# A change to a kernel

A Trainium2 kernel in raw Bass. Each change is traced through the code before it is run; then its result is given, and at the end why.

## The inputs

The reference program's inputs, by name, type and shape:

~~~text
x: float32 [4, 256, 128]
ctx_1024: float32 [4, 512, 128]
mask_BxS2_bk0: bool [4, 512]
mask_BxSxS2_bk1: bool [4, 256, 512]
L0_xattn_Wq: float32 [128, 128]
L0_xattn_bq: float32 [128]
L0_xattn_Wkv: float32 [256, 128]
L0_xattn_bkv: float32 [256]
L0_xattn_qn_w: float32 [8]
L0_xattn_qn_b: float32 [8]
L0_xattn_kn_w: float32 [8]
L0_xattn_kn_b: float32 [8]
L0_xattn_Wo: float32 [128, 128]
L0_xattn_bo: float32 [128]
L0_ffn_Wq: float32 [128, 128]
L0_ffn_bq: float32 [128]
L0_ffn_Wk: float32 [128, 128]
L0_ffn_bk: float32 [128]
L0_ffn_Wv: float32 [128, 128]
L0_ffn_bv: float32 [128]
L0_ffn_Wo: float32 [128, 128]
L0_ffn_bo: float32 [128]
L0_ffn_gW: float32 [128, 8]
L0_ffn_gb: float32 [8]
L0_ffn_W1: float32 [8, 128, 256]
L0_ffn_b1: float32 [8, 256]
L0_ffn_W2: float32 [8, 256, 128]
L0_ffn_b2: float32 [8, 128]
L0_ffn_ln1_g: float32 [128]
L0_ffn_ln1_b: float32 [128]
L0_ffn_ln2_g: float32 [128]
L0_ffn_ln2_b: float32 [128]
L1_xattn_Wq: float32 [128, 16, 8]
L1_xattn_bq: float32 [16, 8]
L1_xattn_Wk: float32 [128, 16, 8]
L1_xattn_bk: float32 [16, 8]
L1_xattn_Wv: float32 [128, 16, 8]
L1_xattn_bv: float32 [16, 8]
L1_xattn_Wo: float32 [16, 8, 128]
L1_xattn_bo: float32 [128]
L1_ffn_w_router: float32 [128, 8]
L1_ffn_b_router: float32 [8]
L1_ffn_w1: float32 [8, 128, 512]
L1_ffn_b1: float32 [8, 512]
L1_ffn_w2: float32 [8, 512, 128]
L1_ffn_b2: float32 [8, 128]
~~~

## The kernel

This version passes the check below. Parts that the changes do not touch are left out, as marked.

~~~python
import concourse.bass as bass
from concourse import mybir
from contextlib import ExitStack
F32 = mybir.dt.float32
BF16 = mybir.dt.bfloat16
U8 = mybir.dt.uint8
U32 = mybir.dt.uint32
ALU = mybir.AluOpType
ACT = mybir.ActivationFunctionType
AX = mybir.AxisListType
P = 128
B, SQ, SK, D = 4, 256, 512, 128
H, DH = 16, 8
TOK = B * SQ
NT = TOK // P
HU = 4
UPB = H // HU
UNITS = B * UPB
QT = SQ // P
E = 8
CH = 512
QPART = (0, 0, 0, 1, 1, 2)
KPART = (0, 1, 2, 0, 1, 0)
K_RUNS = ((0, 3), (3, 2), (5, 1))
ROW_MASK, ROW_MAX = 64, 96
KROWS = ROW_MAX + 1
VW = 32
MASKED = -(2.0 ** 99)
LOWEST = -3.0e38
ISQ = DH ** -0.5
class Phase:
    def __init__(self, name, nk, sem, qk_norm, mask):
        self.name, self.nk, self.qk_norm, self.mask = name, nk, qk_norm, mask
        self.kw = nk * P
        kc = B * self.kw // CH
        jobs = []
        for c in range(kc):
            jobs.append(("k", c))
            if c < TOK // CH:
                jobs.append(("q", c))
        self.jobs = jobs
        self.vt = B * nk
        s = lambda what: sem(f"{name}_{what}")
        self.w_loaded = s("w_loaded")
        self.proj_ready = s("proj_ready")
        self.u_ready = qk_norm and s("u_ready")
        self.cent_ready = qk_norm and s("cent_ready")
        self.sq_ready = qk_norm and s("sq_ready")
        self.var_ready = qk_norm and s("var_ready")
        self.sd_ready = qk_norm and s("sd_ready")
        self.full_ready = s("full_ready")
        self.hi_ready = s("hi_ready")
        self.rest_ready = s("rest_ready")
        self.mid_ready = s("mid_ready")
        self.parts_ready = s("parts_ready")
        self.kept = [s(f"kept{r}") for r in range(2)]
        self.placed = s("placed")
        self.maskrow_placed = mask != "full" and s("maskrow_placed")
        self.v_ps = s("v_ps")
        self.v_ready = s("v_ready")
        self.v_masked = mask == "key" and s("v_masked")
        self.vcur_ready = s("vcur_ready")
        self.max_ps = s("max_ps")
        self.max_done = s("max_done")
        self.max_row = s("max_row")
        self.max_placed = [s(f"max_placed{r}") for r in range(2)]
        self.st_ps = s("st_ps")
        self.exp_done = s("exp_done")
        self.pv_done = s("pv_done")
        self.o_ready = s("o_ready")
        self.ot_ps = s("ot_ps")
        self.rd_ready = s("rd_ready")
        self.norm_done = s("norm_done")
        self.att_ps = s("att_ps")
        self.att_ready = s("att_ready")
        self.out_ps = s("out_ps")
        self.out_done = s("out_done")
def batches(a, j):
    kind, c = a.jobs[j]
    w = a.kw if kind == "k" else SQ
    return range(c * CH // w, (c + 1) * CH // w), w
def kept_total(a, j):
    return sum(16 * len(batches(a, i)[0]) for i in range(j % 2, j + 1, 2))
def placed_total(a):
    return sum(16 * len(batches(a, j)[0]) * len(K_RUNS if a.jobs[j][0] == "k" else QPART)
               for j in range(len(a.jobs)))
class NormSemaphores:
    def __init__(self, sem):
        self.var_ready = sem("norm_var_ready")
        self.sd_ready = sem("norm_sd_ready")
        self.done = sem("norm_done")
        self.t_ps = sem("norm_t_ps")
        self.t_ready = sem("norm_t_ready")
class Norm:
    def __init__(self, i, halves_before, tiles_before, shared):
        self.i, self.half0, self.tile0 = i, halves_before, tiles_before
        self.var_ready, self.sd_ready, self.done = shared.var_ready, shared.sd_ready, shared.done
        self.t_ps, self.t_ready = shared.t_ps, shared.t_ready
class GateSemaphores:
    def __init__(self, sem):
        self.logit_ps = sem("gate_logit_ps")
        self.shifted = sem("gate_shifted")
        self.gate_exp = sem("gate_exp")
        self.weight_ready = sem("gate_weight_ready")
        self.wt_ps = sem("gate_wt_ps")
        self.wt_ready = sem("gate_wt_ready")
        self.b2_ps = sem("gate_b2_ps")
        self.acc_ready = sem("gate_acc_ready")
class Moe:
    def __init__(self, i, ft, sem, gates, act, topk):
        self.i, self.ft, self.act, self.topk, self.gates = i, ft, act, topk, gates
        s = lambda what: sem(f"moe{i}_{what}")
        self.small_loaded = s("small_loaded")
        self.w_loaded = [s(f"w_loaded{r}") for r in range(2)]
        self.up_ps = s("up_ps")
        self.hid_ready = s("hid_ready")
        self.down_ps = s("down_ps")
        self.down_done = s("down_done")
def build(nc, I, out):
    ctx = ExitStack()
    with ctx:
        sb = lambda name, shape, dt=F32: ctx.enter_context(nc.sbuf_tensor(name, shape, dt))
        sem = lambda name: ctx.enter_context(nc.semaphore(name))
        PS = ctx.enter_context(nc.psum_tensor("PS", [P, 8, CH], F32))
        Kop = sb("Kop", [P, B * H, SK], BF16)
        Qop = sb("Qop", [P, B * H, SQ], BF16)
        Kself = Kop[:].rearrange("p a (c k) -> p (a c) k", k=SQ)[:, 0:B * H, :]
        scratch = sb("scratch", [P, 16 * CH])
        X = sb("X", [P, NT, D])
        XN = sb("XN", [P, NT, D])
        XB = sb("XB", [P, NT, D])
# ... lines 132 to 134 left out
        parts = sb("parts", [P, 2, 3, CH], BF16)
        Vall = sb("Vall", [P, B * H, 4, DH + 1])
        Vcur = sb("Vcur", [P, 2, 4, HU, VW])
        mqk = sb("mqk", [P, B * QT, SK], BF16)
        mkq = sb("mkq", [P, B * 2, 2 * SQ], BF16)
        osb = sb("osb", [P, 2, SQ])
        mst = sb("mst", [P, 2, 32], BF16)
        mtr = sb("mtr", [P, 2, 32], BF16)
        ident = sb("ident", [P, P])
        identb = sb("identb", [P, P], BF16)
# ... lines 145 to 165 left out
        W = {}
# ... lines 167 to 184 left out
        prob = scratch[:].rearrange("p (r c) -> p r c", r=2)
# ... lines 186 to 190 left out
        pool_rows = sem("pool_rows")
# ... lines 192 to 198 left out
        A = [Phase("ax", 4, sem, True, "key"), Phase("as", 2, sem, False, None),
# ... lines 200 to 203 left out
        N = [Norm(i, 2 * (i - (i > 3)), NT * i + (i > 2), norms) for i in range(6)]
        gate_sems = GateSemaphores(sem)
        M = [Moe(0, 2, sem, gate_sems, ACT.Relu, 2), Moe(1, 4, sem, gate_sems, ACT.Gelu, 1)]
        identb_ready = sem("identb_ready")
        mqk_ready = sem("mqk_ready")
        bcast = lambda ap, n: ap.partition_broadcast(n)
        kept_q = nc.dram_tensor("kept_q", (B, 3 * DH, H, SQ), BF16, kind="Internal").ap()
        kept_k = {nk: nc.dram_tensor(f"kept_k{nk}", (B, 3 * DH, H, nk * P), BF16, kind="Internal").ap()
# ... lines 212 to 214 left out
        def _(sp):
# ... lines 216 to 236 left out
            def place_parts(a):
                def place(j):
                    sp.wait_ge(a.kept[j % 2], kept_total(a, j))
                    k = a.jobs[j][0] == "k"
                    op = (Kop if a.nk == 4 else Kself) if k else Qop
                    back = (kept_k[a.nk] if k else kept_q)
                    for b in batches(a, j)[0]:
                        for first, n in (K_RUNS if k else [(t, 1) for t in range(len(QPART))]):
                            part = (KPART if k else QPART)[first]
                            sp.dma_start(op[first * DH:(first + n) * DH, b * H:(b + 1) * H, :],
                                         back[b, part * DH:(part + n) * DH, :, :]).then_inc(a.placed, 16)
                for j, (kind, c) in enumerate(a.jobs):
# ... lines 249 to 251 left out
                    for i, b in enumerate(bs):
                        sp.dma_start(back[b].rearrange("(s d) h t -> (d h) s t", s=3),
                                     parts[:, j % 2, :, i * w:(i + 1) * w]).then_inc(a.kept[j % 2], 16)
                    if j:
                        place(j - 1)
                place(len(a.jobs) - 1)
            def place_max(a, u, par, half):
                sp.wait_ge(a.max_row, u + 1)
                for g in range(4):
                    dst = Qop[ROW_MAX:ROW_MAX + 1, bass.ds(u * HU, HU), :].rearrange(
                        "o h (q g j) -> o (h q) g j", q=QT, g=4)[:, :, g, :]
                    sp.dma_start(dst, mtr[32 * g:32 * g + HU * QT, par, :]).then_inc(a.max_placed[par], 16)
            def attention(a):
                if a.mask == "key":
                    sp.wait_ge(maskrow_ready, 1)
                    for h in range(H):
                        sp.dma_start(
                            Kop[ROW_MASK:ROW_MASK + 1, :, :].rearrange("o (b h) k -> o b h k", h=H)[:, :, h, :],
                            maskrow.rearrange("o (b k) -> o b k", b=B)).then_inc(a.maskrow_placed, 16)
                place_parts(a)
                place_max(a, 0, 0, 0)
                place_max(a, 1, 1, 0)
                with sp.Fori(1, UNITS // 2) as k:
                    place_max(a, 2 * k, 0, k)
                    place_max(a, 2 * k + 1, 1, k)
            def experts(i, m):
                def load(e, slot, name):
                    w = m.ft * P
                    sp.dma_start(w1s[:, slot, 0:w + m.ft], I[f"w1{i}"][bass.ds(e, 1), :, :].rearrange("e p f -> p (e f)")).then_inc(m.w_loaded[slot], 16)
                    sp.dma_start(w2s[:, slot, 0:w], I[f"w2{i}"][bass.ds(e, 1), :, :].rearrange("e p f -> p (e f)")).then_inc(m.w_loaded[slot], 16)
                load(0, 0, "")
                load(1, 1, "")
                with sp.Fori(1, E // 2) as k:
                    sp.wait_ge(m.down_ps, (2 * k - 1) * NT)
                    load(2 * k, 0, "")
                    sp.wait_ge(m.down_ps, 2 * k * NT)
                    load(2 * k + 1, 1, "")
            attention(A[0])
            sp.wait_ge(A[0].pv_done, UNITS)
            sp.dma_start(mkq_raw, I["mask1_kq"]).then_inc(masks_loaded, 16)
            sp.wait_ge(zerorow_ready, 1)
            for h in range(H):
                sp.dma_start(
                    Kop[ROW_MASK:ROW_MASK + 1, :, :].rearrange("o (b h) k -> o b h k", h=H)[:, :, h, :],
                    zrow.rearrange("o (b k) -> o b k", b=B)).then_inc(A[1].maskrow_placed, 16)
            attention(A[1])
            sp.wait_ge(A[1].pv_done, UNITS)
            experts(0, M[0])
            sp.wait_ge(M[0].down_ps, E * NT)
            attention(A[2])
            sp.wait_ge(A[2].pv_done, UNITS)
            experts(1, M[1])
            sp.wait_ge(M[1].down_done, E * NT)
            sp.dma_start(out.rearrange("(t p) d -> p t d", p=P), XB[:]).then_inc(stored, 16)
            sp.wait_ge(stored, 16)
        @block.gpsimd
        def _(pool):
            nc.gpsimd.memset(Qop[32:64, :, :].bitcast(F32), 0.0).then_inc(pool_rows, 1)
            pool.wait_ge(pool_rows, 1)
            nc.gpsimd.memset(Qop[64:96, :, :], 1.0).then_inc(pool_rows, 1)
            pool.wait_ge(pool_rows, 2)
            nc.gpsimd.memset(Kop[96:128, 0:32, :], -1.0).then_inc(pool_rows, 1)
            pool.wait_ge(pool_rows, 3)
            nc.gpsimd.memset(Vcur[:], 0.0)
            nc.gpsimd.memset(mst[:], 0.0)
            nc.gpsimd.memset(eps6[:], 1e-6)
            nc.gpsimd.memset(zrow, 0.0).then_inc(zerorow_ready, 1)
            for e in range(E):
                nc.gpsimd.memset(iota[:, e:e + 1], float(e))
            nc.gpsimd.memset(Vall[:], 1.0).then_inc(pool_const, 1)
            pool.wait_ge(masks_loaded, 16 * 3)
            nc.gpsimd.tensor_scalar(mqk[:], mraw, MASKED, None,
                                    ALU.mult).then_inc(mqk_ready, 1)
            def stage(a, u, par, first=False):
                if not first:
                    pool.wait_ge(a.pv_done, u - 1)
                src = Vall[:, bass.ds(u * HU, HU), 0:a.nk, :].rearrange("p h k d -> p k h d")
                last = nc.gpsimd.tensor_copy(Vcur[:, par, 0:a.nk, :, 0:DH + 1], src)
                last.then_inc(a.vcur_ready, 1)
            for a in A:
                if a.mask == "key":
                    pool.wait_ge(a.v_ready, a.vt)
                    pool.wait_ge(dve_const, 1)
                    for t in range(a.vt):
                        b, k = divmod(t, a.nk)
                        v = Vall[:, b * H:(b + 1) * H, k, :]
                        nc.gpsimd.tensor_scalar(v, v, keep[:, t:t + 1], None, ALU.mult).then_inc(a.v_masked, 1)
                    pool.wait_ge(a.v_masked, a.vt)
                else:
                    pool.wait_ge(a.v_ready, a.vt)
                stage(a, 0, 0, True)
                stage(a, 1, 1, True)
                with pool.Fori(1, UNITS // 2) as k:
                    stage(a, 2 * k, 0)
                    stage(a, 2 * k + 1, 1)
                if a.mask == "key":
                    pool.wait_ge(a.vcur_ready, UNITS)
                    nc.gpsimd.memset(Vall[:], 1.0).then_inc(pool_const, 1)
        @block.scalar
        def _(act):
            def norm_sd(n):
                act.wait_ge(n.var_ready, n.i + 1)
                nc.scalar.activation(sd[:], veps[:], ACT.Sqrt).then_inc(n.sd_ready, 1)
            def norm_transposed(n):
                for half in range(2):
                    act.wait_ge(n.t_ps, n.half0 + half + 1)
                    nc.scalar.copy(xT[:, half * CH:(half + 1) * CH], PS[:, 6 + half, :]).then_inc(n.t_ready, 1)
            def prepare(a):
                nj = len(a.jobs)
                if a.qk_norm:
                    act.wait_ge(pool_const, 1)
                    for j in range(nj):
                        act.wait_ge(a.cent_ready, j + 1)
                        nc.scalar.copy(cbuf[:, j, :], PS[:, j, :])
                        nc.scalar.activation(ubuf[:, j, :], PS[:, j, :], ACT.Square).then_inc(a.sq_ready, 1)
                    for j in range(nj):
                        act.wait_ge(a.var_ready, j + 1)
                        nc.scalar.activation(ubuf[:, j, :], PS[:, j, :], ACT.Sqrt, bias=eps6[:]).then_inc(a.sd_ready, 1)
                for j in range(nj):
                    r = j % 2
                    act.wait_ge(a.full_ready, j + 1)
                    if j >= 2:
                        act.wait_ge(a.kept[r], kept_total(a, j - 2))
                    nc.scalar.copy(parts[:, r, 0, :], ubuf[:, j, :]).then_inc(a.hi_ready, 1)
                    act.wait_ge(a.rest_ready, j + 1)
                    nc.scalar.copy(parts[:, r, 1, :], rbuf[:, r, :]).then_inc(a.mid_ready, 1)
            def exps(a, u, par, first=False):
                if not first:
                    act.wait_ge(a.pv_done, u - 1)
                for i in range(a.nk):
                    act.wait_ge(a.st_ps, u * a.nk + i + 1)
                    bank = 2 + 2 * (i % 2)
                    nc.scalar.activation(prob[:, par, i * 2 * CH:(i + 1) * 2 * CH],
                                         PS[:, bank:bank + 2, :], ACT.Exp).then_inc(a.exp_done, 1)
            def evacuate(a, u, par, first=False):
                act.wait_ge(a.pv_done, u + 1)
                if not first:
                    act.wait_ge(a.ot_ps, u - 1)
                nc.scalar.copy(osb[:, par, :], PS[:, 6, 0:SQ]).then_inc(a.o_ready, 1)
            def attention(i, a):
                exps(a, 0, 0, True)
                exps(a, 1, 1, True)
                evacuate(a, 0, 0, True)
                exps(a, 2, 0)
                evacuate(a, 1, 1, True)
                with act.Fori(1, UNITS // 2 - 1) as k:
                    exps(a, 2 * k + 1, 1)
                    evacuate(a, 2 * k, 0)
                    exps(a, 2 * k + 2, 0)
                    evacuate(a, 2 * k + 1, 1)
                exps(a, UNITS - 1, 1)
                evacuate(a, UNITS - 2, 0)
                evacuate(a, UNITS - 1, 1)
                for half in range(2):
                    act.wait_ge(a.att_ps, half + 1)
                    nc.scalar.mul(xT[:, half * CH:(half + 1) * CH], PS[:, half, :],
                                  ISQ if i == 2 else 1.0).then_inc(a.att_ready, 1)
            def gates(m):
                act.wait_ge(m.gates.shifted, m.i + 1)
                nc.scalar.activation(gl[1][:], gl[0][:], ACT.Exp).then_inc(m.gates.gate_exp, 1)
                act.wait_ge(m.gates.wt_ps, m.i + 1)
                nc.scalar.copy(wT[:].rearrange("e (a c) -> e a c", a=2), PS[0:E, 1:3, :]).then_inc(m.gates.wt_ready, 1)
            def experts(i, m):
                def hidden(e, j, n0):
                    c = j % 2
                    if n0 is not None:
                        act.wait_ge(m.down_ps, n0)
                    for f in range(m.ft):
                        act.wait_ge(m.up_ps, (e * 2 + c) * m.ft + f + 1)
                        bank = (j * m.ft + f) % 4
                        nc.scalar.activation(hid[:, c, f, :], PS[:, bank, :], m.act,
                                             bias=w1s[:, j // 2, m.ft * P + f:m.ft * P + f + 1]).then_inc(m.hid_ready, 1)
# ... lines 424 to 454 left out
        def _(dve):
            steps = [0]
            def link(ins):
                steps[0] += 1
                ins.then_inc(dve_step, 1)
                dve.wait_ge(dve_step, steps[0])
            def count(ins):
                steps[0] += 1
                ins.then_inc(dve_step, 1)
            def sync():
                dve.wait_ge(dve_step, steps[0])
            V = nc.vector
            def over_tiles(t):
                return t[:].unsqueeze(1).to_broadcast([P, NT, D])
# ... lines 469 to 504 left out
            def split(a, j):
                r = j % 2
                dve.wait_ge(a.hi_ready, j + 1)
                V.tensor_tensor(rbuf[:, r, :], ubuf[:, j, :], parts[:, r, 0, :],
                                ALU.subtract).then_inc(a.rest_ready, 1)
                dve.wait_ge(a.mid_ready, j + 1)
                V.tensor_tensor(parts[:, r, 2, :], rbuf[:, r, :], parts[:, r, 1, :],
                                ALU.subtract).then_inc(a.parts_ready, 1)
            def values(i, a):
                if i == 0:
                    dve.wait_ge(pool_const, 1)
                if i == 1:
                    dve.wait_ge(pool_const, 2)
                for t in range(a.vt):
                    b, k = divmod(t, a.nk)
                    if t % 4 == 0:
                        dve.wait_ge(a.v_ps, t // 4 + 1)
                    V.tensor_tensor(Vall[:, b * H:(b + 1) * H, k, 0:DH],
                                    PS[:, 6 + t // 4 % 2, t % 4 * D:(t % 4 + 1) * D].rearrange("p (h d) -> p h d", d=DH),
                                    W[f"bv{i}"][:].rearrange("p (h d) -> p h d", d=DH), ALU.add).then_inc(a.v_ready, 1)
            def maxima(a, u, par, first=False):
                if not first:
                    dve.wait_ge(a.max_row, u - 1)
                for s in range(2 * a.nk):
                    dve.wait_ge(a.max_ps, u * 2 * a.nk + s + 1)
                    if a.nk == 4:
                        V.tensor_reduce(mst[:, par, s:s + 1], PS[:, s % 2, :], AX.X, ALU.max).then_inc(a.max_done, 1)
                    else:
                        hp, q = divmod(s, 2)
                        V.tensor_reduce(mst[:, par, 4 * hp + q:4 * hp + q + 3:2],
                                        PS[:, s % 2, :].rearrange("p (h k) -> p h k", h=2), AX.X,
                                        ALU.max).then_inc(a.max_done, 1)
                dve.wait_ge(a.max_done, (u + 1) * 2 * a.nk)
                if not first:
                    dve.wait_ge(a.max_placed[par], (u - par) * 32)
                V.transpose(mtr[:, par, :], mst[:, par, :]).then_inc(a.max_row, 1)
            def normalise(a, u, par, first=False):
                dve.wait_ge(a.ot_ps, u + 1)
                o = PS[:, 7, :].rearrange("p (r q h c) -> p r q h c", r=2, q=QT, h=HU)[:, 0]
                rd = rden[:, par, :].rearrange("p (q h) -> p q h", q=QT)
                V.reciprocal(rd, o[:, :, :, DH]).then_inc(a.rd_ready, 1)
                dve.wait_ge(a.rd_ready, u + 1)
                dst = att[:, bass.ds(u // UPB, 1), :, bass.ds(u % UPB * HU * DH, HU * DH)].rearrange(
                    "p b q (h d) -> p (b q) h d", h=HU)
                V.tensor_tensor(dst, o[:, :, :, 0:DH],
                                rd.unsqueeze(3).to_broadcast([P, QT, HU, DH]), ALU.mult).then_inc(a.norm_done, 1)
            def attention(i, a):
                maxima(a, 0, 0, True)
                maxima(a, 1, 1, True)
                maxima(a, 2, 0)
                maxima(a, 3, 1)
                maxima(a, 4, 0)
                if i == 0:
                    dve.wait_ge(mqk_ready, 1)
                normalise(a, 0, 0)
                with dve.Fori(1, UNITS // 2 - 2) as k:
                    maxima(a, 2 * k + 3, 1)
                    normalise(a, 2 * k - 1, 1)
                    maxima(a, 2 * k + 4, 0)
                    normalise(a, 2 * k, 0)
                maxima(a, UNITS - 1, 1)
                for u in range(UNITS - 5, UNITS):
                    normalise(a, u, u % 2)
            def project_out(i, a, res, dst):
                for t in range(NT):
                    dve.wait_ge(a.out_ps, t // 4 + 1)
                    V.tensor_tensor(dst[:, t, :], PS[:, 2 + t // 4, t % 4 * D:(t % 4 + 1) * D], res[:, t, :],
                                    ALU.add).then_inc(a.out_done, 1)
                dve.wait_ge(a.out_done, NT)
            def gates(i, m, res):
# ... lines 575 to 604 left out
                V.tensor_tensor(XB[:], PS[:, 3:5, :].rearrange("p a (t d) -> p (a t) d", d=D), res[:],
                                ALU.add).then_inc(m.gates.acc_ready, 1)
                dve.wait_ge(m.gates.acc_ready, m.i + 1)
            def experts(i, m):
                def add(e, first=False):
                    for t in range(NT):
                        n = e * NT + t
                        dve.wait_ge(m.down_ps, n + 1)
                        if not first:
                            dve.wait_ge(m.down_done, n + 1 - NT)
                        V.scalar_tensor_tensor(XB[:, t, :], PS[:, 4 + t % 4, 0:D],
                                               gw_[:, t, bass.ds(e, 1)], XB[:, t, :],
                                               ALU.mult, ALU.add).then_inc(m.down_done, 1)
                add(0, True)
                with dve.Fori(1, E) as e:
                    add(e)
                dve.wait_ge(m.down_done, E * NT)
            dve.wait_ge(masks_loaded, 16 * 3)
            V.memset(Kop[32:64, :, :].bitcast(F32), 0.0)
            V.memset(Kop[64:96, :, :].bitcast(F32), 0.0)
            V.memset(Kop[96:128, 32:64, :], -1.0)
            V.tensor_copy(keep[:], keepraw[:]).then_inc(dve_const, 1)
            link(V.tensor_copy(maskrow, maskrow_raw))
            V.tensor_scalar(maskrow, maskrow, 1.0, -MASKED, ALU.subtract, ALU.mult).then_inc(maskrow_ready, 1)
# ... lines 629 to 668 left out
        def _(pe):
            mm = nc.tensor.matmul
            def norm_transpose(n, extra=0):
                pe.wait_ge(const_loaded, 16 * 8)
                for half in range(2):
                    pe.wait_ge(n.done, n.tile0 + 4 * half + 4)
                    if extra:
                        pe.wait_ge(n.done, n.tile0 + NT + extra)
                    for t in range(4 * half, 4 * half + 4):
                        last = nc.tensor.transpose(PS[:, 6 + half, t % 4 * P:(t % 4 + 1) * P], XN[:, t, :], ident[:])
                    last.then_inc(n.t_ps, 1)
            def prepare(i, a, n):
                pe.wait_ge(a.w_loaded, 16 * 8)
                pe.wait_ge(ctx_loaded, 16)
                for j, (kind, c) in enumerate(a.jobs):
                    src = xT if kind == "q" else a.src
                    if j == 0 or src is xT:
                        pe.wait_ge(n.t_ready, n.half0 + 2)
                    mm(PS[:, j, :], W[f"{kind}{i}"][:], src[:, c * CH:(c + 1) * CH], start=True, stop=True).then_inc(a.proj_ready, 1)
                if a.qk_norm:
                    for j in range(len(a.jobs)):
                        pe.wait_ge(a.u_ready, j + 1)
                        mm(PS[:, j, :], cmat[:], ubuf[:, j, :], start=True, stop=True).then_inc(a.cent_ready, 1)
                    for j in range(len(a.jobs)):
                        pe.wait_ge(a.sq_ready, j + 1)
                        mm(PS[:, j, :], gmat[:], ubuf[:, j, :], start=True, stop=True).then_inc(a.var_ready, 1)
                for t in range(a.vt):
                    if t % 4 == 0 and t >= 8:
                        pe.wait_ge(a.v_ready, t - 4)
                    last = mm(PS[:, 6 + t // 4 % 2, t % 4 * D:(t % 4 + 1) * D], a.src[:, t * P:(t + 1) * P],
                              W[f"v{i}"][:], start=True, stop=True)
                    if t % 4 == 3:
                        last.then_inc(a.v_ps, 1)
            def max_slot(a, u, s, par, first=False):
                n = u * 2 * a.nk + s
                if not (first and s < 2):
                    pe.wait_ge(a.max_done, n - 1)
                if a.nk == 4:
                    h, q = divmod(s, 2)
                    full = a.mask == "full"
                    if full:
                        mm(PS[:, s % 2, :], identb[:], mqk[:, bass.ds(u // UPB * QT + q, 1), :].rearrange("p o k -> p (o k)"),
                           start=True, stop=False)
                    last = mm(PS[:, s % 2, :], Qop[0:ROW_MAX, bass.ds(u * HU + h, 1), q * P:(q + 1) * P].rearrange("p o q -> p (o q)"),
                              Kop[0:ROW_MAX, bass.ds(u * HU + h, 1), :].rearrange("p o k -> p (o k)"), start=not full, stop=True)
                else:
                    hp, q = divmod(s, 2)
                    for i in range(2):
                        h = 2 * hp + i
                        last = mm(PS[:, s % 2, i * SQ:(i + 1) * SQ],
                                  Qop[0:ROW_MAX, bass.ds(u * HU + h, 1), q * P:(q + 1) * P].rearrange("p o q -> p (o q)"),
                                  Kself[0:ROW_MAX, bass.ds(u * HU + h, 1), :].rearrange("p o k -> p (o k)"), start=True, stop=True)
                last.then_inc(a.max_ps, 1)
            def score_slot(a, u, s, par, first=False):
                n = u * a.nk + s
                if not (first and s < 2):
                    pe.wait_ge(a.exp_done, n - 1)
                for half in range(2):
                    bank = 2 + 2 * (s % 2) + half
                    if a.mask == "full":
                        mm(PS[:, bank, :], identb[:], mkq[:, bass.ds(u // UPB * 2 + half, 1), :].rearrange("p o k -> p (o k)"),
                           start=True, stop=False, skip_group_check=True)
                    for kk in range(2):
                        if a.nk == 4:
                            h, kt, K = s, 2 * half + kk, Kop
                        else:
                            h, kt, K = 2 * s + half, kk, Kself
                        last = mm(PS[:, bank, kk * SQ:(kk + 1) * SQ],
                                  K[0:KROWS, bass.ds(u * HU + h, 1), kt * P:(kt + 1) * P].rearrange("p o k -> p (o k)"),
                                  Qop[0:KROWS, bass.ds(u * HU + h, 1), :].rearrange("p o q -> p (o q)"),
                                  start=a.mask != "full", stop=True, skip_group_check=True)
                last.then_inc(a.st_ps, 1)
            def value_tile(a, u, par, kt):
                for h in range(HU):
                    last = mm(PS[32 * h:32 * h + 32, 6, 0:SQ], Vcur[:, par, kt, h, :],
                              prob[:, par, (h * a.nk + kt) * SQ:(h * a.nk + kt + 1) * SQ],
                              start=kt == 0, stop=kt == a.nk - 1)
                if kt == a.nk - 1:
                    last.then_inc(a.pv_done, 1)
            def to_tokens(a, u, par, first=False):
                pe.wait_ge(a.o_ready, u + 1)
                if not first:
                    pe.wait_ge(a.norm_done, u)
                for q in range(QT):
                    last = nc.tensor.transpose(PS[:, 7, q * P:(q + 1) * P], osb[:, par, q * P:(q + 1) * P], ident[:])
                last.then_inc(a.ot_ps, 1)
            def step(a, u, par, half, maxes=True, scores=True, values=True, tokens=True, first=False, ftok=False):
                if scores:
                    pe.wait_ge(a.max_placed[par], half * 64 + 64)
                if tokens:
                    to_tokens(a, u - 2, par, ftok)
                for i in range(a.nk):
                    if maxes:
                        max_slot(a, u + 2, 2 * i, par)
                        max_slot(a, u + 2, 2 * i + 1, par)
                    if scores:
                        score_slot(a, u, i, par, first)
                    if values:
                        if i == 0:
                            pe.wait_ge(a.exp_done, u * a.nk)
                            pe.wait_ge(a.vcur_ready, u)
                            if not first_values(u):
                                pe.wait_ge(a.o_ready, u - 1)
                        value_tile(a, u - 1, 1 - par, i)
            def first_values(u):
                return isinstance(u, int) and u == 1
            def attention(i, a):
                pe.wait_ge(a.placed, placed_total(a))
                if i < 2:
                    pe.wait_ge(a.maskrow_placed, 16 * H)
                pe.wait_ge(a.v_ready, a.vt)
                if i == 1:
                    pe.wait_ge(mkq_ready, 1)
                if a.mask == "full":
                    pe.wait_ge(mqk_ready, 1)
                for u in range(2):
                    for s in range(2 * a.nk):
                        max_slot(a, u, s, u % 2, first=u == 0)
                step(a, 0, 0, 0, values=False, tokens=False, first=True)
                step(a, 1, 1, 0, tokens=False)
                step(a, 2, 0, 1, ftok=True)
                with pe.Fori(1, UNITS // 2 - 2) as k:
                    step(a, 2 * k + 1, 1, k)
                    step(a, 2 * k + 2, 0, k + 1)
                step(a, UNITS - 3, 1, UNITS // 2 - 2)
                step(a, UNITS - 2, 0, UNITS // 2 - 1, maxes=False)
                step(a, UNITS - 1, 1, UNITS // 2 - 1, maxes=False)
                step(a, UNITS, 0, 0, maxes=False, scores=False)
                to_tokens(a, UNITS - 1, 1)
                pe.wait_ge(a.norm_done, UNITS)
                for half in range(2):
                    for t in range(4 * half, 4 * half + 4):
                        last = nc.tensor.transpose(PS[:, half, t % 4 * P:(t % 4 + 1) * P], att[:, t // QT, t % QT, :], ident[:])
                    last.then_inc(a.att_ps, 1)
                for t in range(NT):
                    if t % 4 == 0:
                        pe.wait_ge(a.att_ready, t // 4 + 1)
                    last = mm(PS[:, 2 + t // 4, t % 4 * D:(t % 4 + 1) * D], xT[:, t * P:(t + 1) * P], W[f"o{i}"][:],
                       start=True, stop=True)
                    if t % 4 == 3:
                        last.then_inc(a.out_ps, 1)
# ... lines 810 to 825 left out
                def up(e, j, first=False):
                    c = j % 2
                    if c == 0:
                        pe.wait_ge(m.w_loaded[j // 2], (e - j // 2) * 16 + 32)
                    for f in range(m.ft):
                        n = (e * 2 + c) * m.ft + f
                        if not (first and c * m.ft + f < 4):
                            pe.wait_ge(m.hid_ready, n - 3)
                        mm(PS[:, (j * m.ft + f) % 4, :], w1s[:, j // 2, f * P:(f + 1) * P],
                           xT[:, c * CH:(c + 1) * CH], start=True, stop=True).then_inc(m.up_ps, 1)
                def down(e, j, first=False):
                    c = j % 2
                    pe.wait_ge(m.hid_ready, (e * 2 + c + 1) * m.ft)
                    for t in range(4):
                        n = e * NT + 4 * c + t
                        if not (first and c == 0):
                            pe.wait_ge(m.down_done, n - 3)
                        for f in range(m.ft):
                            last = mm(PS[:, 4 + t, 0:D], hid[:, c, f, t * P:(t + 1) * P],
                                      w2s[:, j // 2, f * D:(f + 1) * D], start=f == 0, stop=f == m.ft - 1)
                        last.then_inc(m.down_ps, 1)
# ... lines 847 to 879 left out
def kernel(**inputs):
# ... lines 881 to 884 left out
    rows = lambda a: np.ascontiguousarray(a)
# ... lines 886 to 894 left out
    def up(w, b, ft):
        return rows(np.concatenate([w, b.reshape(E, ft, P).transpose(0, 2, 1)], 2))
    def down(w, ft):
        return rows(w.reshape(E, ft, P, D).transpose(0, 2, 1, 3).reshape(E, P, ft * D))
    a = {
# ... lines 900 to 902 left out
        "mask0_col": rows(m0.reshape(B * SK // P, P).T),
        "mask1_qk": rows(m1.reshape(B * QT, P, SK).transpose(1, 0, 2)),
        "mask1_kq": rows(m1.reshape(B, SQ, SK // P, P).transpose(3, 0, 2, 1).reshape(P, B * 2, 2 * SQ)),
        "ident": np.eye(P, dtype=np.float32), "cmat": centre, "gmat": mean,
        "lnw": rows(np.stack([heads(g[x0 + n]) for n in ("qn_w", "qn_b", "kn_w", "kn_b")], 1)),
        "wq0": by_dim(g[x0 + "Wq"].T), "wk0": by_dim(Wkv[:D].T), "wv0": rows(Wkv[D:].T), "wo0": rows(g[x0 + "Wo"].T),
        "bq0": col(by_dim(g[x0 + "bq"])), "bk0": col(by_dim(bkv[:D])), "bv0": rows(bkv[D:]), "bo0": g[x0 + "bo"],
# ... lines 910 to 917 left out
        "gateW1": g[f1 + "w_router"], "gateB1": g[f1 + "b_router"], "b21": g[f1 + "b2"],
        "w11": up(g[f1 + "w1"], g[f1 + "b1"], 4), "w21": down(g[f1 + "w2"], 4),
    }
    nc = bacc.Bacc("TRN2", target_bir_lowering=False, num_devices=1, dynamic_dma_scratch_size=4096)
    aps = {n: nc.dram_tensor("in_" + n, v.shape, mybir.dt.from_np(v.dtype), kind="ExternalInput").ap()
           for n, v in a.items()}
    out = nc.dram_tensor("out", (TOK, D), F32, kind="ExternalOutput").ap()
# ... lines 925 to 928 left out
~~~

## The check

Each version is built for the chip and then run in the instruction-level simulator with its race detector on. The run must end, and the outputs must be finite and agree with the reference within bounds. A version can fail by a data race, a semaphore race, a deadlock, NaN or inf, wrong values, a read of memory that it has not written, or a refusal by the build. The simulator fills memory that was never written with NaN and refuses most reads of bytes that still belong to an earlier tile.

## Change 1, to the kernel above

~~~diff
--- before.py
+++ after.py
@@ -27,6 +27,8 @@
 VW = 32
 MASKED = -(2.0 ** 99)
 LOWEST = -3.0e38
+ONES_PAIR = 1.0019378662109375
+MINUS_ONES_PAIR = -1.0058441162109375
 ISQ = DH ** -0.5
 class Phase:
     def __init__(self, name, nk, sem, qk_norm, mask):
@@ -60,8 +62,11 @@
         self.v_ready = s("v_ready")
         self.v_masked = mask == "key" and s("v_masked")
         self.vcur_ready = s("vcur_ready")
+        self.mcur_ready = mask == "full" and s("mcur_ready")
         self.max_ps = s("max_ps")
         self.max_done = s("max_done")
+        self.max_half = mask == "full" and s("max_half")
+        self.max_col = mask == "full" and s("max_col")
         self.max_row = s("max_row")
         self.max_placed = [s(f"max_placed{r}") for r in range(2)]
         self.st_ps = s("st_ps")
@@ -138,6 +143,10 @@
         mqk = sb("mqk", [P, B * QT, SK], BF16)
         mkq = sb("mkq", [P, B * 2, 2 * SQ], BF16)
         osb = sb("osb", [P, 2, SQ])
+        mcur = sb("mcur", [P, 2, QT, SK], BF16)
+        junk = parts[:].rearrange("p r s c -> p (r s) c")
+        mstf = sb("mstf", [P, 2, 32])
+        gate = sb("gate", [P, 2, 4])
         mst = sb("mst", [P, 2, 32], BF16)
         mtr = sb("mtr", [P, 2, 32], BF16)
         ident = sb("ident", [P, P])
@@ -263,6 +272,10 @@
                     sp.dma_start(dst, mtr[32 * g:32 * g + HU * QT, par, :]).then_inc(a.max_placed[par], 16)
             def attention(a):
                 if a.mask == "key":
+                    sp.wait_ge(pool_rows, B + 1)
+                    for half in range(2):
+                        sp.dma_start(Kop[ROW_MAX:ROW_MAX + 1, half * 32:(half + 1) * 32, :].rearrange("o a k -> o (a k)").bitcast(F32),
+                                     I["minus_ones"]).then_inc(a.maskrow_placed, 16)
                     sp.wait_ge(maskrow_ready, 1)
                     for h in range(H):
                         sp.dma_start(
@@ -306,12 +319,9 @@
             sp.wait_ge(stored, 16)
         @block.gpsimd
         def _(pool):
-            nc.gpsimd.memset(Qop[32:64, :, :].bitcast(F32), 0.0).then_inc(pool_rows, 1)
-            pool.wait_ge(pool_rows, 1)
-            nc.gpsimd.memset(Qop[64:96, :, :], 1.0).then_inc(pool_rows, 1)
-            pool.wait_ge(pool_rows, 2)
-            nc.gpsimd.memset(Kop[96:128, 0:32, :], -1.0).then_inc(pool_rows, 1)
-            pool.wait_ge(pool_rows, 3)
+            for b in range(B):
+                nc.gpsimd.memset(Kop[:, b * H:(b + 1) * H, :].bitcast(F32), 0.0).then_inc(pool_rows, 1)
+            nc.gpsimd.memset(Qop[:].bitcast(F32), ONES_PAIR).then_inc(pool_rows, 1)
             nc.gpsimd.memset(Vcur[:], 0.0)
             nc.gpsimd.memset(mst[:], 0.0)
             nc.gpsimd.memset(eps6[:], 1e-6)
@@ -328,6 +338,11 @@
                 src = Vall[:, bass.ds(u * HU, HU), 0:a.nk, :].rearrange("p h k d -> p k h d")
                 last = nc.gpsimd.tensor_copy(Vcur[:, par, 0:a.nk, :, 0:DH + 1], src)
                 last.then_inc(a.vcur_ready, 1)
+            def stage_mask(a, u, par, first=False):
+                if a.mask == "full":
+                    if not first:
+                        pool.wait_ge(a.max_row, u - 1)
+                    nc.gpsimd.tensor_copy(mcur[:, par, :, :], mqk[:, bass.ds(u // UPB * QT, QT), :]).then_inc(a.mcur_ready, 1)
             for a in A:
                 if a.mask == "key":
                     pool.wait_ge(a.v_ready, a.vt)
@@ -339,11 +354,19 @@
                     pool.wait_ge(a.v_masked, a.vt)
                 else:
                     pool.wait_ge(a.v_ready, a.vt)
+                stage_mask(a, 0, 0, True)
+                stage_mask(a, 1, 1, True)
                 stage(a, 0, 0, True)
                 stage(a, 1, 1, True)
-                with pool.Fori(1, UNITS // 2) as k:
+                stage_mask(a, 2, 0)
+                stage_mask(a, 3, 1)
+                with pool.Fori(1, UNITS // 2 - 1) as k:
                     stage(a, 2 * k, 0)
+                    stage_mask(a, 2 * k + 2, 0)
                     stage(a, 2 * k + 1, 1)
+                    stage_mask(a, 2 * k + 3, 1)
+                stage(a, UNITS - 2, 0)
+                stage(a, UNITS - 1, 1)
                 if a.mask == "key":
                     pool.wait_ge(a.vcur_ready, UNITS)
                     nc.gpsimd.memset(Vall[:], 1.0).then_inc(pool_const, 1)
@@ -378,11 +401,10 @@
             def exps(a, u, par, first=False):
                 if not first:
                     act.wait_ge(a.pv_done, u - 1)
-                for i in range(a.nk):
-                    act.wait_ge(a.st_ps, u * a.nk + i + 1)
-                    bank = 2 + 2 * (i % 2)
-                    nc.scalar.activation(prob[:, par, i * 2 * CH:(i + 1) * 2 * CH],
-                                         PS[:, bank:bank + 2, :], ACT.Exp).then_inc(a.exp_done, 1)
+                for s in range(2 * a.nk):
+                    act.wait_ge(a.st_ps, u * 2 * a.nk + s + 1)
+                    nc.scalar.activation(prob[:, par, s * CH:(s + 1) * CH], PS[:, 4 + s % 2, :],
+                                         ACT.Exp).then_inc(a.exp_done, 1)
             def evacuate(a, u, par, first=False):
                 act.wait_ge(a.pv_done, u + 1)
                 if not first:
@@ -525,16 +547,31 @@
             def maxima(a, u, par, first=False):
                 if not first:
                     dve.wait_ge(a.max_row, u - 1)
-                for s in range(2 * a.nk):
-                    dve.wait_ge(a.max_ps, u * 2 * a.nk + s + 1)
-                    if a.nk == 4:
-                        V.tensor_reduce(mst[:, par, s:s + 1], PS[:, s % 2, :], AX.X, ALU.max).then_inc(a.max_done, 1)
-                    else:
-                        hp, q = divmod(s, 2)
-                        V.tensor_reduce(mst[:, par, 4 * hp + q:4 * hp + q + 3:2],
-                                        PS[:, s % 2, :].rearrange("p (h k) -> p h k", h=2), AX.X,
-                                        ALU.max).then_inc(a.max_done, 1)
-                dve.wait_ge(a.max_done, (u + 1) * 2 * a.nk)
+                if a.mask == "full":
+                    dve.wait_ge(a.mcur_ready, u + 1)
+                    dve.wait_ge(mqk_ready, 1)
+                    for s in range(2 * a.nk):
+                        if s % 2 == 0:
+                            dve.wait_ge(a.max_ps, u * 2 * a.nk + s + 2)
+                            V.memset(gate[:, par, s // 2:s // 2 + 1], 0.0)
+                        V.tensor_tensor_reduce(out=junk[:, s % 4, :], in0=PS[:, s % 4, :], in1=mcur[:, par, s % 2, :],
+                                               scale=1.0, scalar=LOWEST, op0=ALU.add, op1=ALU.max,
+                                               accum_out=mstf[:, par, s:s + 1]).then_inc(
+                                                   a.max_done if s % 2 else a.max_half, 1)
+                    dve.wait_ge(a.max_done, (u + 1) * a.nk)
+                    V.tensor_copy(mst[:, par, 0:2 * a.nk], mstf[:, par, 0:2 * a.nk]).then_inc(a.max_col, 1)
+                    dve.wait_ge(a.max_col, u + 1)
+                else:
+                    for p in range(a.nk):
+                        dve.wait_ge(a.max_ps, u * 2 * a.nk + 2 * p + 2)
+                        banks = PS[:, p % 2 * 2:p % 2 * 2 + 2, :]
+                        if a.nk == 4:
+                            V.tensor_reduce(mst[:, par, 2 * p:2 * p + 2], banks, AX.X, ALU.max).then_inc(a.max_done, 1)
+                        else:
+                            V.tensor_reduce(mst[:, par, 4 * p:4 * p + 4].rearrange("p (i q) -> p q i", q=2),
+                                            banks.rearrange("p q (i k) -> p q i k", i=2), AX.X,
+                                            ALU.max).then_inc(a.max_done, 1)
+                    dve.wait_ge(a.max_done, (u + 1) * a.nk)
                 if not first:
                     dve.wait_ge(a.max_placed[par], (u - par) * 32)
                 V.transpose(mtr[:, par, :], mst[:, par, :]).then_inc(a.max_row, 1)
@@ -620,9 +657,6 @@
                     add(e)
                 dve.wait_ge(m.down_done, E * NT)
             dve.wait_ge(masks_loaded, 16 * 3)
-            V.memset(Kop[32:64, :, :].bitcast(F32), 0.0)
-            V.memset(Kop[64:96, :, :].bitcast(F32), 0.0)
-            V.memset(Kop[96:128, 32:64, :], -1.0)
             V.tensor_copy(keep[:], keepraw[:]).then_inc(dve_const, 1)
             link(V.tensor_copy(maskrow, maskrow_raw))
             V.tensor_scalar(maskrow, maskrow, 1.0, -MASKED, ALU.subtract, ALU.mult).then_inc(maskrow_ready, 1)
@@ -699,44 +733,36 @@
                               W[f"v{i}"][:], start=True, stop=True)
                     if t % 4 == 3:
                         last.then_inc(a.v_ps, 1)
-            def max_slot(a, u, s, par, first=False):
+            def max_slot(a, u, s, first=False):
+                n = u * 2 * a.nk + s
+                if s % 2 == 0 and not (first and s < 4):
+                    pe.wait_ge(a.max_done, u * a.nk + s // 2 - 1)
+                bank = s % 4
+                hp, q = divmod(s, 2)
+                if a.nk == 4:
+                    last = mm(PS[:, bank, :], unit_head(Qop, u, hp, ROW_MAX, q * P, P),
+                              unit_head(Kop, u, hp, ROW_MAX, 0, SK), start=True, stop=True)
+                else:
+                    for i in range(2):
+                        last = mm(PS[:, bank, i * SQ:(i + 1) * SQ], unit_head(Qop, u, 2 * hp + i, ROW_MAX, q * P, P),
+                                  unit_head(Kself, u, 2 * hp + i, ROW_MAX, 0, SQ), start=True, stop=True)
+                last.then_inc(a.max_ps, 1)
+            def unit_head(op, u, h, rows, first, n):
+                return op[0:rows, bass.ds(u * HU + h, 1), first:first + n].rearrange("p o c -> p (o c)")
+            def score_slot(a, u, s, first=False):
                 n = u * 2 * a.nk + s
                 if not (first and s < 2):
-                    pe.wait_ge(a.max_done, n - 1)
-                if a.nk == 4:
-                    h, q = divmod(s, 2)
-                    full = a.mask == "full"
-                    if full:
-                        mm(PS[:, s % 2, :], identb[:], mqk[:, bass.ds(u // UPB * QT + q, 1), :].rearrange("p o k -> p (o k)"),
-                           start=True, stop=False)
-                    last = mm(PS[:, s % 2, :], Qop[0:ROW_MAX, bass.ds(u * HU + h, 1), q * P:(q + 1) * P].rearrange("p o q -> p (o q)"),
-                              Kop[0:ROW_MAX, bass.ds(u * HU + h, 1), :].rearrange("p o k -> p (o k)"), start=not full, stop=True)
-                else:
-                    hp, q = divmod(s, 2)
-                    for i in range(2):
-                        h = 2 * hp + i
-                        last = mm(PS[:, s % 2, i * SQ:(i + 1) * SQ],
-                                  Qop[0:ROW_MAX, bass.ds(u * HU + h, 1), q * P:(q + 1) * P].rearrange("p o q -> p (o q)"),
-                                  Kself[0:ROW_MAX, bass.ds(u * HU + h, 1), :].rearrange("p o k -> p (o k)"), start=True, stop=True)
-                last.then_inc(a.max_ps, 1)
-            def score_slot(a, u, s, par, first=False):
-                n = u * a.nk + s
-                if not (first and s < 2):
                     pe.wait_ge(a.exp_done, n - 1)
-                for half in range(2):
-                    bank = 2 + 2 * (s % 2) + half
-                    if a.mask == "full":
-                        mm(PS[:, bank, :], identb[:], mkq[:, bass.ds(u // UPB * 2 + half, 1), :].rearrange("p o k -> p (o k)"),
-                           start=True, stop=False, skip_group_check=True)
-                    for kk in range(2):
-                        if a.nk == 4:
-                            h, kt, K = s, 2 * half + kk, Kop
-                        else:
-                            h, kt, K = 2 * s + half, kk, Kself
-                        last = mm(PS[:, bank, kk * SQ:(kk + 1) * SQ],
-                                  K[0:KROWS, bass.ds(u * HU + h, 1), kt * P:(kt + 1) * P].rearrange("p o k -> p (o k)"),
-                                  Qop[0:KROWS, bass.ds(u * HU + h, 1), :].rearrange("p o q -> p (o q)"),
-                                  start=a.mask != "full", stop=True, skip_group_check=True)
+                bank = 4 + s % 2
+                h, kt0 = divmod(2 * s, a.nk)
+                K = Kop if a.nk == 4 else Kself
+                if a.mask == "full":
+                    mm(PS[:, bank, :], identb[:], mkq[:, bass.ds(u // UPB * 2 + s % 2, 1), :].rearrange("p o k -> p (o k)"),
+                       start=True, stop=False, skip_group_check=True)
+                for kk in range(2):
+                    last = mm(PS[:, bank, kk * SQ:(kk + 1) * SQ],
+                              unit_head(K, u, h, KROWS, (kt0 + kk) * P, P), unit_head(Qop, u, h, KROWS, 0, SQ),
+                              start=a.mask != "full", stop=True, skip_group_check=True)
                 last.then_inc(a.st_ps, 1)
             def value_tile(a, u, par, kt):
                 for h in range(HU):
@@ -758,14 +784,14 @@
                 if tokens:
                     to_tokens(a, u - 2, par, ftok)
                 for i in range(a.nk):
-                    if maxes:
-                        max_slot(a, u + 2, 2 * i, par)
-                        max_slot(a, u + 2, 2 * i + 1, par)
-                    if scores:
-                        score_slot(a, u, i, par, first)
+                    for s in (2 * i, 2 * i + 1):
+                        if maxes:
+                            max_slot(a, u + 2, s)
+                        if scores:
+                            score_slot(a, u, s, first)
                     if values:
                         if i == 0:
-                            pe.wait_ge(a.exp_done, u * a.nk)
+                            pe.wait_ge(a.exp_done, u * 2 * a.nk)
                             pe.wait_ge(a.vcur_ready, u)
                             if not first_values(u):
                                 pe.wait_ge(a.o_ready, u - 1)
@@ -775,15 +801,13 @@
             def attention(i, a):
                 pe.wait_ge(a.placed, placed_total(a))
                 if i < 2:
-                    pe.wait_ge(a.maskrow_placed, 16 * H)
+                    pe.wait_ge(a.maskrow_placed, 16 * (H + 2 * (i == 0)))
                 pe.wait_ge(a.v_ready, a.vt)
                 if i == 1:
                     pe.wait_ge(mkq_ready, 1)
-                if a.mask == "full":
-                    pe.wait_ge(mqk_ready, 1)
                 for u in range(2):
                     for s in range(2 * a.nk):
-                        max_slot(a, u, s, u % 2, first=u == 0)
+                        max_slot(a, u, s, first=u == 0)
                 step(a, 0, 0, 0, values=False, tokens=False, first=True)
                 step(a, 1, 1, 0, tokens=False)
                 step(a, 2, 0, 1, ftok=True)
@@ -903,6 +927,7 @@
         "mask0_col": rows(m0.reshape(B * SK // P, P).T),
         "mask1_qk": rows(m1.reshape(B * QT, P, SK).transpose(1, 0, 2)),
         "mask1_kq": rows(m1.reshape(B, SQ, SK // P, P).transpose(3, 0, 2, 1).reshape(P, B * 2, 2 * SQ)),
+        "minus_ones": np.full((1, B * H * SK // 4), MINUS_ONES_PAIR, np.float32),
         "ident": np.eye(P, dtype=np.float32), "cmat": centre, "gmat": mean,
         "lnw": rows(np.stack([heads(g[x0 + n]) for n in ("qn_w", "qn_b", "kn_w", "kn_b")], 1)),
         "wq0": by_dim(g[x0 + "Wq"].T), "wk0": by_dim(Wkv[:D].T), "wv0": rows(Wkv[D:].T), "wo0": rows(g[x0 + "Wo"].T),
@@ -918,7 +943,7 @@
         "gateW1": g[f1 + "w_router"], "gateB1": g[f1 + "b_router"], "b21": g[f1 + "b2"],
         "w11": up(g[f1 + "w1"], g[f1 + "b1"], 4), "w21": down(g[f1 + "w2"], 4),
     }
-    nc = bacc.Bacc("TRN2", target_bir_lowering=False, num_devices=1, dynamic_dma_scratch_size=4096)
+    nc = bacc.Bacc("TRN2", target_bir_lowering=False, num_devices=1, dynamic_dma_scratch_size=1024)
     aps = {n: nc.dram_tensor("in_" + n, v.shape, mybir.dt.from_np(v.dtype), kind="ExternalInput").ap()
            for n, v in a.items()}
     out = nc.dram_tensor("out", (TOK, D), F32, kind="ExternalOutput").ap()
~~~

### Trace

1. Hunks in order.
 - Constants: `ONES_PAIR`, `MINUS_ONES_PAIR`.
 - Phase: `mcur_ready`, `max_half`, `max_col` for the "full" phase.
 - SBUF: `mcur`, `mstf`, `gate`, and `junk`, a view of `parts`.
 - SP: waits `pool_rows` 5, then two DMAs of -1 into `Kop` row 96.
 - Pool: four memsets of all of `Kop`, one of all of `Qop`; `stage_mask` copies `mqk` to `mcur`; the stage loop is re-cut.
 - ACT: `exps` reads one bank, 4 or 5, per step.
 - DVE: `maxima` rewritten over bank pairs 0-1 and 2-3; three memsets of `Kop` removed.
 - PE: `max_slot` on banks 0-3, `score_slot` on 4-5, new counts, `mqk_ready` wait removed.
 - Host: `minus_ones`; DMA scratch 4096 to 1024.

2. Constants. 1.0019378662109375 is 1 + 16256/2^23, bits 0x3F803F80, which is two bf16 ones. -1.0058441162109375 is -(1 + 49024/2^23), bits 0xBF80BF80, two bf16 values of -1. The destination half row has 32·512 = 16384 bf16 = 8192 fp32, and `B * H * SK // 4` is 8192. Values and shape agree.

3. Do the operand rows hold the right values? Parts fill rows 0-47 of both operands. Rows 48-63 are now 1 in `Qop` (0 before) and 0 in `Kop`, product 0. Row 64 is 1 times the mask; rows 65-95 are 1 times 0. Row 96 is the placed maximum times -1. `KROWS` = 97, so the zeros in `Kop` rows 97-127 are never read. `Kself` is a view of the first 32 heads, whose row 96 is also -1. The contraction is unchanged.

4. Can a placing DMA overtake a memset? Pool increments `pool_rows` 4 + 1 times, and `sp.wait_ge(pool_rows, B + 1)` stands in `attention(A[0])` before the -1 rows, mask rows and `place_parts`. No other instruction shown increments `pool_rows`, so 5 means all five are complete. The memsets have disjoint outputs. The DVE memsets that went away covered rows now zeroed by Pool, and the mask-row DMA stands behind the same wait. PE waits 16·(16+2) = 288 for phase 0, matching 2 + 16 DMAs, and 256 for phase 1. Ordered.

5. `max_slot` bank reuse. Pair m = u·nk + s//2 uses banks 0-1 or 2-3 by parity, since nk is even. Pair m waits `max_done` ≥ m - 1, so pair m - 2 is reduced. With nk = 4: u=0, s=4 waits 1; u=1, s=0 waits 3; u=15, s=6 waits 62. The first two pairs skip the wait. Banks 2-3 were projection banks; `placed` comes after the split of every job, hence after their evacuation.

6. Non-full reductions. For nk = 4, [P,2,512] reduces to columns 2p, 2p+1, the old s. For nk = 2, the output view `p (i q) -> p q i` puts (q,i) at 4p + 2i + q, the old `4 * hp + q` with stride 2. DVE waits `max_ps` for both slots of the pair. `max_done` rises nk per unit, and the final wait is (u+1)·nk. Same columns.

7. Full reductions. `tensor_tensor_reduce` takes one PSUM input and one SBUF input; the Trainium skill's PSUM page says a Vector instruction may take at most one tensor input from PSUM, which this keeps. Output `junk` is bf16 in SBUF, the accumulator output fp32. Mask plus score then max gives the earlier value; the copy to `mst` rounds to bf16 as before.

8. Even slots raise `max_half`, which nobody waits on. Can a column of `mstf`, or a bank, be released early? The odd instruction follows on the same queue and raises `max_done`. The Trainium skill's Vector page says the next op does not start until the pipe empties, yet warns that this alone does not make a read-after-write safe, naming a semaphore or an intervening op as what does. Here the odd reduction intervenes and its semaphore is awaited before the copy; `max_col` then guards the transpose. PE's rewrite of an even bank likewise follows the odd completion.

9. `junk[:, s % 4]` repeats at s + 4. DVE's wait for slots 4-5 is met by PE only after PE waited for pair 0, so the earlier write has landed. Across units the same chain holds. As for `parts` itself: the first `junk` write follows `max_ps`, which follows `placed`, which follows the kept DMAs reading `parts`. This is the last attention phase. `gate` and `mstf` alternate by `par` under `max_row` ≥ u - 1.

10. `mcur`. Unit u waits `max_row` ≥ u - 1, so unit u-2's transpose, behind all its reductions, has run. DVE waits `mcur_ready` ≥ u + 1 before reading. Is Pool's read of `mqk` ordered after Pool's own write? DVE waits `mqk_ready` in phase 0 before `normalise(a, 0, 0)`, and Pool later waits on `v_ready` raised by that DVE stream. The chain also satisfies the GPSIMD page's call for a wait between dependent Pool instructions.

11. Does Pool's order deadlock? It runs masks 0,1; stages 0,1; masks 2,3; then for k=1..6 stage 2k, mask 2k+2, stage 2k+1, mask 2k+3; then stages 14,15. PE step u needs mask u+2, queued behind stage u, which needs `pv_done` u - 1, raised in step u-1. Step 2: mask 4 behind stage 2, `pv_done` 1, from step 1, whose own maxima need only mask 3. Step 7: mask 9 behind stage 7, `pv_done` 6, from step 6. Step 13: mask 15 behind stage 13, `pv_done` 12. `vcur_ready` u needs stage u-1, earlier still. No cycle.

12. Scores. Slot n uses bank 4 + n%2 and waits `exp_done` ≥ n - 1, so n-2 is read. `divmod(2 * s, nk)` gives tile h·nk + kt = 2s + kk, offset s·512 + kk·256, exactly what `value_tile` reads. For nk = 4, kt0 = 2·(s%2) matches mask index `s % 2`; for nk = 2, h = s, kt0 = 0. Values wait u·2nk, all exps of unit u-1. With step 0, s=2 waits 1, which ACT can supply.

13. At phase end, transposes use banks 0-1 and the output projection 2-3, after `norm_done` UNITS. DVE passed the last `max_done` wait before the last normalisations, so both pairs are free.

14. Space grows by 4096 + 256 + 32 = 4384 bytes, with the scratch cut by 3072; the total cannot be formed because allocations are left out. No Pool DMA appears in the printed lines. The left-out parts of prepare, gates, experts and kernel are not guessed at.

15. Nothing found stands as a fault. The riskiest new access is `junk` over `parts`, closed by `pe.wait_ge(a.placed, placed_total(a))` ahead of the first `max_ps`; next is `mcur`, closed by `pool.wait_ge(a.max_row, u - 1)`. The forecast is a pass, with residual doubt on the unprinted space total and on the builder's acceptance of the new reduction.

Verdict before the run: it passes the check (chance of passing: 82 in 100).

### Result

The version passed the check.

## Why change 1 passed

A near version produced NaN or inf:

~~~text
NonfiniteError: dt.float32@PS_set+2560:[[4096, 128], [1, 512]]_acted has 1 nonfinite elements, 0.00152587890625%
~~~

From that version to this one:

~~~diff
--- before.py
+++ after.py
@@ -29,4 +29,5 @@
 LOWEST = -3.0e38
 ONES_PAIR = 1.0019378662109375
+MINUS_ONES_PAIR = -1.0058441162109375
 ISQ = DH ** -0.5
 class Phase:
@@ -927,5 +928,5 @@
         "mask1_qk": rows(m1.reshape(B * QT, P, SK).transpose(1, 0, 2)),
         "mask1_kq": rows(m1.reshape(B, SQ, SK // P, P).transpose(3, 0, 2, 1).reshape(P, B * 2, 2 * SQ)),
-        "minus_ones": np.full((1, B * H * SK // 4), -ONES_PAIR, np.float32),
+        "minus_ones": np.full((1, B * H * SK // 4), MINUS_ONES_PAIR, np.float32),
         "ident": np.eye(P, dtype=np.float32), "cmat": centre, "gmat": mean,
         "lnw": rows(np.stack([heads(g[x0 + n]) for n in ("qn_w", "qn_b", "kn_w", "kn_b")], 1)),
~~~

The easiest break is row 96 of `Kop`. Its bf16 values of -1 now arrive through a DMA as fp32 words from `I["minus_ones"]`, each word holding two keys.

Negating an fp32 word flips only its top bit. `ONES_PAIR` is 0x3F803F80, so `-ONES_PAIR` is 0xBF803F80: one half reads -1, the other still +1. `MINUS_ONES_PAIR` is 0xBF80BF80, -1 in both halves. The bf16 and fp32 bit layouts decide this, and it follows from the code's numbers.

`score_slot` contracts `KROWS` = 97 rows, so row 96 multiplies the maximum placed in `Qop`. With -1 the exponent receives score minus maximum; with +1, on every other key, score plus maximum, which can overflow.

The message fits. Step 4096 and offset 2560 = 5 · 512 place the read in bank 5, a bank of `PS[:, 4 + s % 2, :]` in `exps`, and `_acted` points to the activation. The share 0.00152587890625% is 1 of 128 · 512 = 65536. The message names no unit or key, so which exponent overflowed is not shown; other wrong weights could have stayed finite. Only these lines differ between the two versions, so the constant is the cause. The simulator pass does not settle a run on a chip, which is not run.

The trace in hindsight. The forecast was right. Step 2 decided it: it expanded `MINUS_ONES_PAIR` to 0xBF80BF80, "two bf16 values of -1", and counted 8192 words per half row. Step 3 tied row 96 to the placed maximum.



The recounts hold: 288 and 256 for `maskrow_placed`, 62 for the last `max_done` wait, 4384 bytes of growth. Step 14 rests on left-out allocations, and the doubt in step 15 about space and the new reduction is settled by the build and the simulated run. Step 15 ranked `junk` as the riskiest access; the near version's run shows that the pair constant was the place that actually broke.

To carry over. When a row of bf16 constants is written as fp32 words, expand each word to bits and check both halves: negating the fp32 word changes the sign of only one of the two bf16 values.
